# A change to a kernel

A Trainium2 kernel in raw Bass. Each change is traced through the code before it is run; then its result is given, and at the end why.

## The inputs

From the reference program:

~~~python
kernel_name = 'mk_adaln_d2_jaxref_r4_5ddfe7'
~~~

The reference program's inputs, by name, type and shape:

~~~text
L0_attn_x: float32 [16, 512, 256]
L0_attn_Wk: float32 [256, 256]
L0_attn_Wq: float32 [256, 256]
L0_attn_Wv: float32 [256, 256]
L0_attn_Wu: float32 [256, 256]
L0_attn_kln_w: float32 [16]
L0_attn_kln_b: float32 [16]
L0_attn_qln_w: float32 [16]
L0_attn_qln_b: float32 [16]
L0_ffn_w1_w: float32 [1024, 256]
L0_ffn_w1_s: float32 [1024]
L0_ffn_w2_w: float32 [1024, 256]
L0_ffn_w2_s: float32 [1024]
L0_ffn_h1_w: float32 [1024, 1024]
L0_ffn_h1_s: float32 [1024]
L0_ffn_h2_w: float32 [1024, 1024]
L0_ffn_h2_s: float32 [1024]
L0_ffn_w3_w: float32 [256, 1024]
L0_ffn_w3_s: float32 [256]
L0_c: float32 [16, 256]
L0_wmod: float32 [256, 1536]
L1_attn_W_in: float32 [256, 1024]
L1_attn_W_xproj: float32 [512, 96]
L1_attn_W_dt: float32 [64, 512]
L1_attn_b_dt: float32 [512]
L1_attn_A_log: float32 [512, 16]
L1_attn_D: float32 [512]
L1_attn_W_out: float32 [512, 256]
L1_ffn_weight: float32 [256, 256]
L1_ffn_bias: float32 [256]
L1_c: float32 [16, 256]
L1_wmod: float32 [256, 1536]
~~~

## The kernel

This version passes the check below. Parts that the changes do not touch are left out, as marked.

~~~python
from contextlib import ExitStack
import numpy as np
import concourse.bass as bass
from concourse import mybir
F32 = mybir.dt.float32
F32R = mybir.dt.float32r
I32 = mybir.dt.int32
ALU = mybir.AluOpType
ACT = mybir.ActivationFunctionType
AX = mybir.AxisListType
P = 128
D = 256
DC = D // P
T = 512
TT = T // P
HEADS = 16
HS = D // HEADS
HC = P // HS
HID = 1024
HM = HID // P
# ... lines 21 to 24 left out
FT = HM // 2 + 2 * HM + D // P
LN_EXP = "natural_log_exp_and_others"
BC2 = RANK + 2 * NS
# ... lines 28 to 36 stand in the diff
    ctx = ExitStack()
    with ctx:
        def sb(name, shape, dt=F32):
            return ctx.enter_context(nc.sbuf_tensor(name, shape, dt))
        def sem(name):
            s = ctx.enter_context(nc.semaphore(name))
            sems.append(s)
            return s
# ... lines 45 to 56 stand in the diff
        wout = sb("wout", [P, IM, D])
        wdq = sb("wdq", [P, DC, D])
        bc_sel = sb("bc_sel", [P, 2 * NS], F32R)
# ... lines 60 to 63 left out
        s3 = sb("s3", [P, DC])
        ffb = sb("ffb", [P, DC])
# ... lines 66 to 72 stand in the diff
        m1 = sb("m1", [P, 6 * DC])
        m2 = sb("m2", [P, 6 * DC])
        g3 = sb("g3", [P, DC])
        gbias = sb("gbias", [P, DC])
        xn = sb("xn", [P, DC, T])
        xa = sb("xa", [P, DC, T])
# ... lines 79 to 97 left out
        def part(at, *dims):
            n = int(np.prod(dims))
            v = room[:, at - REST:at - REST + n] if at >= REST else kept[:, at:at + n]
            if len(dims) == 1:
                return v
            names = "abcd"[:len(dims)]
            kw = {names[i]: dims[i] for i in range(1, len(dims))}
            return v.rearrange(f"p ({' '.join(names)}) -> p {' '.join(names)}", **kw)
        REST = 7168
        h3 = part(0, DC, T)
# ... lines 108 to 134 stand in the diff
        gate = ln_x
        full = [ln_s[:, 0, :], ln_s[:, 1, :], h_ln[:, 0, :], h_ln[:, 1, :]]
        q_am = sb("q_am", [P, PAIR])
        q_sc = sb("q_sc", [P, PAIR])
        bc_parts = sb("bc_parts", [P, T], F32R)
        ps = ctx.enter_context(nc.psum_tensor("ps", [P, 8, 512], F32))
        def bank(i):
            return ps[:, i, :]
        loaded = sem("loaded")
        set_pe, set_act, set_dve, set_pool = (sem(f"set_{e}") for e in ("pe", "act", "dve", "pool"))
        x_loaded = sem("x_loaded")
        stored = sem("stored")
        mod_ready = sem("mod_ready")
        ln_mean, ln_cent, ln_sq, ln_var, ln_log, ln_rstd, ln_norm, ln_out = (
# ... lines 149 to 161 stand in the diff
        lo_stored = [sem(f"lo_stored{i}") for i in range(2)]
        stage_loaded = [sem(f"stage_loaded{i}") for i in range(3)]
        w_rounded, w_split, w_measured, flag_turned = (sem(n) for n in ("w_rounded", "w_split", "w_measured", "flag_turned"))
        up_done, gate_ready, gated_up, up_rounded, mid_done, gelu_done, hid_split, ffn_added = (
            sem(n) for n in ("up_done", "gate_ready", "gated_up", "up_rounded", "mid_done", "gelu_done", "hid_split", "ffn_added"))
        h_rounded, h_split, att_in = (sem(n) for n in ("h_rounded", "h_split", "att_in"))
        xp_done, xp_copied, xd_done, xd_copied, xd_split, dt_done, dt_min, dt_exp, dt_log, dt_ready, u_ready, acc_init = (
            sem(n) for n in ("xp_done", "xp_copied", "xd_done", "xd_copied", "xd_split", "dt_done", "dt_min", "dt_exp", "dt_log",
# ... lines 170 to 204 left out
        def act_affine(act, dst, k, m, scale, shift):
            act.wait_ge(ln_norm, k)
            for c in range(DC):
                act.activation(dst[:, c, :], ln_x[:, c, :], ACT.Identity, bias=m[:, shift + c:shift + c + 1],
                               scale=m[:, scale + c:scale + c + 1]).then_inc(ln_out, 1)
        QN = 13
        Q_POOL = (3, 12)
        def quant(eng, rows, G, own, n, i):
# ... lines 213 to 215 left out
            if i == 0:
                ins = eng.tensor_reduce(q_am[:, 0:G], rows, AX.X, ALU.max, apply_absolute_value=True)
            elif i == 1:
                ins = eng.tensor_scalar(q_sc[:, 0:G], q_am[:, 0:G], 1.0 / 7.5, 1e-30, ALU.mult, ALU.max)
            elif i == 2:
                ins = eng.reciprocal(q_am[:, 0:G], q_sc[:, 0:G])
            elif i == 3:
                ins = eng.tensor_tensor(y, rows, q_am[:, 0:G, None].to_broadcast([P, G, QB]), ALU.mult)
            elif i == 4:
                ins = eng.tensor_scalar(p2.bitcast(I32), y.bitcast(I32), 0x7F800000, None, ALU.bitwise_and)
            elif i == 5:
                ins = eng.tensor_scalar(p2, p2, 1.0, None, ALU.max)
            elif i == 6:
                ins = eng.scalar_tensor_tensor(t1, p2, 1.5 * 2.0 ** 20, y, ALU.mult, ALU.add)
            elif i == 7:
                ins = eng.scalar_tensor_tensor(t1, p2, -1.5 * 2.0 ** 20, t1, ALU.mult, ALU.add)
            elif i == 8:
                ins = eng.tensor_tensor(t2, t1, y, ALU.subtract)
            elif i == 9:
                ins = eng.scalar_tensor_tensor(t2, t2, 16.0, p2, ALU.mult, ALU.is_ge)
            elif i == 10:
                ins = eng.scalar_tensor_tensor(t2, t2, 0.125, p2, ALU.mult, ALU.mult)
            elif i == 11:
                ins = eng.tensor_tensor(t1, t1, t2, ALU.subtract)
            else:
                ins = eng.tensor_tensor(rows, t1, q_sc[:, 0:G, None].to_broadcast([P, G, QB]), ALU.mult)
            ins.then_inc(own, 1)
        c_t = part(REST + 0, DC, B)
        c_s = part(REST + 64, 2, DC * B)
        wm = [part(REST + 2560 + i * DC * 6 * D, DC, 6 * D) for i in range(2)]
# ... lines 246 to 263 stand in the diff
                sp.dma_start(c_in[:, 1, :], a["c1"]).then_inc(loaded, 16)
                sp.dma_start(wm[0], a["wmod0"]).then_inc(loaded, 16)
                sp.dma_start(wm[1], a["wmod1"]).then_inc(loaded, 16)
# ... lines 267 to 272 stand in the diff
                sp.dma_start(xn[:, :, :], a["x_fm"][0]).then_inc(x_loaded, 16)
                sp.wait_ge(x_loaded, 16)
            @block.scalar
            def _(act):
                act.wait_ge(loaded, 16 * n_set)
                act.activation(c_s, c_in, ACT.Silu).then_inc(set_act, 1)
                act.activation(a_neg[:, :, :].rearrange("p a b -> p (a b)"), a_log, ACT.Exp).then_inc(set_act, 1)
                for i in range(2):
                    act.wait_ge(set_pe, 1 + i)
                    act.activation(mod[i][:, :, :].rearrange("p a b -> p (a b)"), ps[:, i, 0:6 * DC * B], ACT.Copy).then_inc(set_act, 1)
# ... lines 283 to 288 stand in the diff
                pe.wait_ge(set_act, 1)
                for i in range(2):
                    for m in range(6 * DC):
                        for c in range(DC):
                            mm = pe.matmul(ps[:, i, m * B:(m + 1) * B], wm[i][:, c, m * P:(m + 1) * P],
                                           c_s[:, i, c * B:(c + 1) * B], start=(c == 0), stop=(c == DC - 1))
                    mm.then_inc(set_pe, 1)
                pe.wait_ge(set_dve, QN)
# ... lines 297 to 305 left out
            def _(dve):
                dve.wait_ge(loaded, 16 * n_set)
                for i in range(QN):
                    quant(dve, ffw, DC * D // QB, set_dve, 0, i)
                w_h = wqk[:, :, :].rearrange("p c (h s) -> p (c h) s", s=HS)
                G = DC * 2 * D // HS
                dve.tensor_reduce(grp, w_h, AX.X, ALU.add).then_inc(set_dve, 1)
                dve.wait_ge(set_dve, QN + 1)
# ... lines 314 to 324 stand in the diff
                        v = mod[i][:, at:at + DC, :]
                        dve.tensor_scalar(v, v, 1.0, None, ALU.add).then_inc(set_dve, 1)
                        n += 1
                    for j, at in enumerate((GA, GB)):
                        v = mod[i][:, at:at + DC, :].rearrange("p a b -> p (a b)")
                        t = tmp_g[:, j * DC * B:(j + 1) * DC * B]
                        dve.tensor_scalar(t, v, 0.0, 2.0, ALU.is_ge, ALU.mult).then_inc(set_dve, 1)
                        dve.scalar_tensor_tensor(v, v, -1.0, v, ALU.mult, ALU.max).then_inc(set_dve, 1)
                        n += 2
                        dve.wait_ge(set_dve, n)
                        dve.tensor_scalar(v, v, 0.25, None, ALU.max).then_inc(set_dve, 1)
                        n += 1
                        dve.wait_ge(set_dve, n)
                        dve.scalar_tensor_tensor(v, t, -1.0, v, ALU.add, ALU.mult).then_inc(set_dve, 1)
                        n += 1
                        dve.wait_ge(set_dve, n)
        X, Y, Z = 6, 7, 5
        EARLY, SCAN_Q, SCAN_STEP = 4, 41, 7
        def early_h(s):
# ... lines 344 to 350 stand in the diff
                if m >= 2:
                    pe.wait_ge(z_ready, m - 1)
                for c in range(DC):
                    mm = pe.matmul(bank(X + m % 2), win[:, c, DI + m * P:DI + (m + 1) * P], h3[:, c, :], start=(c == 0), stop=(c == DC - 1))
                mm.then_inc(z_done, 1)
        def z_act(act, half):
            for m in (2 * half, 2 * half + 1):
                act.wait_ge(z_done, m + 1)
                act.activation(z_s[:, m, :], bank(X + m % 2), ACT.Silu).then_inc(z_ready, 1)
# ... lines 360 to 363 left out
        def side_pe(pe, q, fin, pre, k_fin, k_pre):
# ... lines 365 to 408 left out
            if pre and q >= SCAN_Q:
                n, at = (q - SCAN_Q) // SCAN_STEP, (q - SCAN_Q) % SCAN_STEP
# ... lines 411 to 435 left out
        def side_act(act, q, fin, pre, k_fin, k_pre):
# ... lines 437 to 466 left out
            if pre and q >= SCAN_Q:
                n, at = (q - SCAN_Q) // SCAN_STEP, (q - SCAN_Q) % SCAN_STEP
# ... lines 469 to 483 left out
        def side_dve(dve, q, fin, pre, k_fin, k_pre):
# ... lines 485 to 517 left out
            if pre and q >= SCAN_Q:
                n, at = (q - SCAN_Q) // SCAN_STEP, (q - SCAN_Q) % SCAN_STEP
# ... lines 520 to 542 left out
        def side_pool(pool, q, fin, pre):
            if fin and 25 <= q < 25 + 2 * QN:
                pair, i = (q - 25) // QN, (q - 25) % QN
                if i in Q_POOL:
                    quant(pool, xd_rows[:, pair, :, :], PAIR, quantised, QN * pair, i)
            if pre and q == SCAN_Q:
                for m in range(IM):
                    pool.wait_ge(u_ready, m + 1)
                    pool.tensor_scalar(acc[:, m, :], acc[:, m, :], d_skip[:, m:m + 1], None, ALU.mult).then_inc(acc_init, 1)
            if pre and q >= SCAN_Q:
                n, at = (q - SCAN_Q) // SCAN_STEP, (q - SCAN_Q) % SCAN_STEP
                if n < EARLY and at in (5, 6):
                    for m in (2 * (at - 5), 2 * (at - 5) + 1):
                        s = IM * n + m
                        pool.wait_ge(y_ready, s + 1)
                        if n == 0:
                            pool.wait_ge(acc_init, m + 1)
                        else:
                            pool.wait_ge(acc_done, s - IM + 1)
                        pool.tensor_tensor(acc[:, m, :], acc[:, m, :], early_h(s), ALU.add).then_inc(acc_done, 1)
# ... lines 563 to 584 left out
        def split_act(act, q):
            t = q // 3
            if t < FT and q % 3 == 0:
                act.wait_ge(stage_loaded[t % 3], 16 * (t // 3 + 1))
                if t >= 3:
                    act.wait_ge(hi_stored[t % 3], 16 * (t // 3))
                act.activation(wring[:, t % 3, :], stage[:, t % 3, :], ACT.Copy).then_inc(w_rounded, 1)
        def split_dve(dve, q):
            t = q // 3
            if t < FT and q % 3 == 1:
                dve.wait_ge(w_rounded, t + 1)
                if t >= 2:
                    dve.wait_ge(lo_stored[t % 2], 16 * (t // 2))
                dve.tensor_tensor(wrest[:, t % 2, :], stage[:, t % 3, :], wring[:, t % 3, :].bitcast(F32), ALU.subtract).then_inc(w_split, 1)
            if t < FT and q % 3 == 2:
                dve.wait_ge(w_split, t + 1)
                dve.tensor_reduce(rest_max[:, t:t + 1], wrest[:, t % 2, :].bitcast(F32), AX.X, ALU.max,
                                  apply_absolute_value=True).then_inc(w_measured, 1)
# ... lines 603 to 605 left out
        def find_flag():
            with nc.Block() as block:
# ... lines 608 to 611 left out
                def _(dve):
                    dve.tensor_reduce(rest_col[:, :], rest_max[:, :], AX.X, ALU.max).then_inc(w_measured, 1)
                    dve.wait_ge(flag_turned, 1)
                    dve.tensor_reduce(rest_one[:, :], bank(0)[0:1, 0:P], AX.X, ALU.max).then_inc(w_measured, 1)
# ... lines 616 to 619 left out
                def _(pe):
                    pe.wait_ge(w_measured, FT + 1)
                    pe.transpose(bank(0)[0:1, 0:P], rest_col[:, :], ident[:, :]).then_inc(flag_turned, 1)
            return nc.values_load(rest_flag[0:1, 0:1], engines=(mybir.EngineType.PE, mybir.EngineType.SP), min_val=0, max_val=1)
# ... lines 624 to 641 stand in the diff
                    if first:
                        split_sync(sp)
                    elif att:
                        first_tiles(sp)
# ... lines 646 to 675 stand in the diff
                        if fin:
                            for half in range(2):
                                z_pe(pe, half)
                        for q in range(STEPS):
                            side_pe(pe, q, *side)
# ... lines 681 to 690 left out
                    for t in range(TT):
                        for c in range(DC):
                            mm = pe.matmul(bank(4 + t // 2)[:, (t % 2) * D:(t % 2 + 1) * D], h_ln[:, c, t * P:(t + 1) * P], wv[:, c, :],
                                           start=(c == 0), stop=(c == DC - 1))
                        mm.then_inc(v_done, 1)
                    for t in range(TT):
                        pe.wait_ge(qk_normed, t + 1)
                        for j in range(4):
# ... lines 699 to 755 stand in the diff
                    if not att:
                        if fin:
# ... lines 758 to 760 left out
                        for q in range(STEPS):
# ... lines 762 to 764 left out
                    for c in range(DC):
                        act.activation(h_ln[:, c, :], ln_x[:, c, :], ACT.Identity, bias=m0[:, SA + c:SA + c + 1],
                                       scale=m0[:, CA + c:CA + c + 1]).then_inc(att_in, 1)
                    if fin:
                        z_act(act, 0)
                    for t in range(TT):
# ... lines 771 to 773 left out
                        act.activation(qk_sq, bank(t), ACT.Square, scale=1.0 / float(np.sqrt(HS))).then_inc(qk_squared, 1)
                        if fin and t == 0:
                            z_act(act, 1)
                    act.preload_act_table_set(LN_EXP)
                    act.wait_ge(qk_summed, TT)
# ... lines 779 to 814 stand in the diff
                    picks = [(att, m0, 0, b), (pre, m1, 1, b - 1), (fin, m2, 1, b - 2)]
                    for on, dst, layer, at in picks:
                        if on:
                            src = mod[layer][:, :, at:at + 1] if isinstance(at, int) else mod[layer][:, :, bass.ds(at, 1)]
                            dve.tensor_copy(dst[:, :], src.rearrange("p a b -> p (a b)")).then_inc(mod_ready, 1)
                            n += 1
                    dve.wait_ge(mod_ready, n)
                    if att:
                        dve.tensor_tensor(g3[:, :], m0[:, GB:GB + DC], s3[:, :], ALU.mult).then_inc(mod_ready, 1)
# ... lines 824 to 835 left out
                    for t in range(TT):
                        dve.wait_ge(qk_squared, t + 1)
                        dve.tensor_reduce(qk_var[:, t, :], qk_sq.rearrange("p (h s) -> p h s", s=HS), AX.X, ALU.add).then_inc(qk_summed, 1)
# ... lines 839 to 841 left out
                    for t in range(TT):
                        if t >= 2:
                            dve.wait_ge(qk_turned, t - 1)
# ... lines 845 to 880 stand in the diff
            first = EARLY if scan else 0
            def shares(n):
# ... lines 883 to 893 left out
            with nc.Block() as block:
# ... lines 895 to 912 left out
                def _(pe):
# ... lines 914 to 930 left out
                    def unit(n):
# ... lines 932 to 940 left out
                        else:
# ... lines 942 to 947 left out
                            src = hid_b if HM <= m < 2 * HM else hid_a
# ... lines 949 to 976 left out
                def _(act):
# ... lines 978 to 997 left out
                    def decay(n):
                        for m in range(IM):
# ... lines 1000 to 1002 left out
                            act.activation(a_bar[:, s % 6, :], dt[:, m, :], ACT.Identity, bias=1.0,
                                           scale=a_neg[:, m, n:n + 1]).then_inc(a_ready, 1)
# ... lines 1005 to 1121 left out
        def one_pass(b, att, fin, pre, has_rest=None):
# ... lines 1123 to 1157 left out
def rows_in(w, chunks):
    return np.ascontiguousarray(w.reshape(chunks, P, -1).transpose(1, 0, 2))
def columns(v):
    return np.ascontiguousarray(v.reshape(-1, P).T)
def kernel(**inputs):
    import concourse.bacc as _bacc
    from concourse.bass_utils import run_bass_kernel_spmd as _run
    g = {k: np.asarray(v) for k, v in inputs.items()}
    x = g["L0_attn_x"]
    B = x.shape[0]
    f = np.float32
    a = {}
    x_fm = x.reshape(B, T, DC, P).transpose(0, 3, 2, 1)
# ... lines 1171 to 1177 stand in the diff
        + [g[f"L0_ffn_{n}_w"].reshape(-1, P, HM, P).transpose(0, 3, 2, 1).reshape(-1, P, HM * P) for n in ("h1", "h2", "w3")])
    a["s1"], a["s2"], a["sh1"], a["sh2"], a["s3"] = (
        columns(g[f"L0_ffn_{n}_s"]) for n in ("w1", "w2", "h1", "h2", "w3"))
    for i in range(2):
        a[f"c{i}"] = rows_in(g[f"L{i}_c"].T, DC).reshape(P, -1)
# ... lines 1183 to 1190 left out
    a["a_log"] = rows_in(g["L1_attn_A_log"], IM).reshape(P, -1)
    a["d_skip"] = columns(g["L1_attn_D"])
    a["ffw"] = rows_in(g["L1_ffn_weight"], DC).reshape(P, -1)
    a["ffb"] = columns(g["L1_ffn_bias"])
    part, col = np.arange(P)[:, None], np.arange(P)[None, :]
# ... lines 1196 to 1204 stand in the diff
        arrays[f"in_{name}"] = np.ascontiguousarray(v)
        aps[name] = nc.dram_tensor(f"in_{name}", v.shape, mybir.dt.from_np(v.dtype), kind="ExternalInput").ap()
    y = nc.dram_tensor("out_fm", (B, P, DC, T), F32, kind="ExternalOutput").ap()
# ... lines 1208 to 1211 left out
~~~

## The check

Each version is built for the chip and then run in the instruction-level simulator with its race detector on. The run must end, and the outputs must be finite and agree with the reference within bounds. A version can fail by a data race, a semaphore race, a deadlock, NaN or inf, wrong values, a read of memory that it has not written, or a refusal by the build. The simulator fills memory that was never written with NaN and refuses most reads of bytes that still belong to an earlier tile.

## Change 1, to the kernel above

~~~diff
--- before.py
+++ after.py
@@ -28,9 +28,11 @@
 QB = 32
 BIG = 1.0e30
 LN_EPS = 1e-5
-TRI = [P * i * (i + 1) // 2 for i in range(TT + 1)]
-CAUSAL = TRI[TT]
-KB_AT = [0, 512, 896, 1152]
+QUADS = 4
+S_GROUPS = [[(3, 0)], [(2, 0), (0, 384)], [(1, 0)]]
+T_GROUPS = [[(0, 0)], [(1, 0), (3, 384)], [(2, 0)]]
+G_WIDTH = [512, 512, 256]
+G_AT = [0, 2048, 4096]
 SA, CA, GA, SB, CB, GB = (DC * i for i in range(6))
 def build(nc, a, y_fm, x2_store=None):
     B = a["x_fm"].shape[0] - 1
@@ -45,12 +47,11 @@
         sems = []
         ident = sb("ident", [P, P])
         mean_mat = sb("mean_mat", [P, P])
-        causal = sb("causal", [P, T])
-        head_mask = sb("head_mask", [P, HC])
-        head_rows = sb("head_rows", [P, DC, P])
+        ident_r = sb("ident_r", [P, P], F32R)
+        causal_r = sb("causal_r", [P, P], F32R)
         wqk = sb("wqk", [P, DC, 2 * D])
         wv = sb("wv", [P, DC, D])
-        wu = sb("wu", [P, DC, D])
+        wu = sb("wu", [P, QUADS, D])
         win = sb("win", [P, DC, 2 * DI])
         wxp = sb("wxp", [P, IM, P])
         wdt = sb("wdt", [P, DI])
@@ -66,7 +67,7 @@
         bdt = sb("bdt", [P, IM])
         a_neg = sb("a_neg", [P, IM, NS])
         d_skip = sb("d_skip", [P, IM])
-        qkw = sb("qkw", [P, 4])
+        qkw = sb("qkw", [P, 8])
         eps = sb("eps", [P, 1])
         mod = [sb(f"mod{i}", [P, 6 * DC, B]) for i in range(2)]
         m0 = sb("m0", [P, 6 * DC])
@@ -108,27 +109,22 @@
         dt = part(1024, IM, T)
         u = part(3072, IM, T)
         acc = part(5120, IM, T)
-        v_win = part(REST, HC, TT, P)
-        v_tok = part(REST + 4096, TT, D)
-        q_mask = part(REST + 5120, 4, T)
-        k_t = part(REST + 7168, DC, T)
-        q_t = part(REST + 8192, DC, T)
-        probs = part(REST + 9216, 2, CAUSAL)
-        probs_t = part(REST + 11776, 2, CAUSAL)
+        k_ver = part(REST, 2, DC, T)
+        q_ver = part(REST + 2048, 2, DC, T)
+        probs = [part(REST + 4096 + G_AT[i], 4, G_WIDTH[i]) for i in range(3)]
+        v_pad = part(REST + 9216, TT, HEADS, 32)
+        row_max = part(REST + 11264, 2, TT, P)
+        o_sb = part(REST + 12288, QUADS, T)
         qk_n = part(REST + 14336, 2, 2 * D)
-        rsum4 = part(REST + 15360, TT, P)
+        o_rec = part(REST + 15360, QUADS, TT, 4)
         qk_sq = part(REST + 15872, 2 * D)
-        rsum_t = qk_sq
-        o_t = [part(REST + 14336, T), part(REST + 9216, T)]
-        rsum_1 = part(REST + 9728, T)
+        o_rep = part(REST + 4096, QUADS, TT, P)
         PAIR = 2 * D // QB
         q_y, q_p, q_t1, q_t2, = (part(REST + 16384 + 512 * i, PAIR, QB) for i in range(4))
         z_s = part(REST + 16384, IM, T)
         xd_rows = part(REST + 18432, 2, PAIR, QB)
         x_dbl = part(REST + 19456, T)
         xd_t = part(REST + 18432, DC, T)
-        sums = sb("sums", [P, TT, HEADS])
-        row_min = sb("row_min", [P, TT * HEADS])
         qk_var = sb("qk_var", [P, TT, 2 * HEADS])
         qk_rstd = sb("qk_rstd", [P, TT, 2 * HEADS])
         h_parts = [v[:, 0:DC, :] for v in hid_b]
@@ -149,13 +145,11 @@
             sem(n) for n in ("ln_mean", "ln_cent", "ln_sq", "ln_var", "ln_log", "ln_rstd", "ln_norm", "ln_out"))
         qk_done, v_done, qk_squared, qk_summed, qk_logged, qk_rstd_ready, v_copied, qk_normed, qk_turned = (
             sem(n) for n in ("qk_done", "v_done", "qk_squared", "qk_summed", "qk_logged", "qk_rstd_ready", "v_copied", "qk_normed", "qk_turned"))
-        first_masked, vwin_clear, kt_ready, qt_ready, q_masked, rsum_clear, v_ready = (
-            sem(n) for n in ("first_masked", "vwin_clear", "kt_ready", "qt_ready", "q_masked", "rsum_clear", "v_ready"))
-        scores_done, min_ready, exp_done, turned, pv_done = (
-            sem(n) for n in ("scores_done", "min_ready", "exp_done", "turned", "pv_done"))
-        evac = [sem(f"evac{i}") for i in range(2)]
-        rsum_ready, rsum_turned, rsum_copied, rsum_spread, o_copied, o_normed, att_out, att_added = (
-            sem(n) for n in ("rsum_ready", "rsum_turned", "rsum_copied", "rsum_spread", "o_copied", "o_normed", "att_out", "att_added"))
+        pads_clear, ones_set, ver_act, ver_dve = (sem(n) for n in ("pads_clear", "ones_set", "ver_act", "ver_dve"))
+        s_done, max_ready, max_turned, q_shifted, st_done, exp_done, p_masked, pv_done = (
+            sem(n) for n in ("s_done", "max_ready", "max_turned", "q_shifted", "st_done", "exp_done", "p_masked", "pv_done"))
+        o_copied, o_turned, o_inverted, o_summed, o_spread, o_normed, att_out, att_added = (
+            sem(n) for n in ("o_copied", "o_turned", "o_inverted", "o_summed", "o_spread", "o_normed", "att_out", "att_added"))
         w_loaded = [sem(f"w_loaded{i}") for i in range(3)]
         rest_loaded = [sem(f"rest_loaded{i}") for i in range(2)]
         hi_stored = [sem(f"hi_stored{i}") for i in range(3)]
@@ -246,18 +240,19 @@
         c_in = part(REST + 128, 2, DC * B)
         a_log = part(REST + 256, IM * NS)
         qk_in = part(REST + 384, 4)
+        pair_cols = part(REST + 388, 4)
+        causal_in = part(REST + 2080, P)
         grp = part(REST + 400, DC * 2 * D // HS)
         ffw = part(REST + 1024, DC * D // QB, QB)
         tmp_g = part(REST + 1536, 2 * 2 * DC * B)
         sel_in = part(REST + 2048, 2 * NS)
-        SETUP_LOADS = [(ident, "ident"), (mean_mat, "mean_mat"), (causal, "causal"), (head_mask, "head_mask"),
-                       (head_rows, "head_rows"), (wqk, "wqk"), (wv, "wv"), (wu, "wu"),
+        SETUP_LOADS = [(ident, "ident"), (mean_mat, "mean_mat"), (wqk, "wqk"), (wv, "wv"), (wu, "wu"),
                        (win, "win"), (wxp, "wxp"), (wdt, "wdt"), (wout, "wout"), (s1, "s1"), (s2, "s2"), (sh1, "sh1"),
                        (sh2, "sh2"), (s3, "s3"), (ffb, "ffb"), (bdt, "bdt"), (d_skip, "d_skip")]
         def whole(t):
             return t[tuple(slice(None) for _ in t.shape)]
         with nc.Block() as block:
-            n_set = len(SETUP_LOADS) + 8
+            n_set = len(SETUP_LOADS) + 10
             @block.sync
             def _(sp):
                 sp.dma_start(c_in[:, 0, :], a["c0"]).then_inc(loaded, 16)
@@ -267,6 +262,8 @@
                 sp.dma_start(a_log, a["a_log"]).then_inc(loaded, 16)
                 sp.dma_start(sel_in, a["bc_sel"]).then_inc(loaded, 16)
                 sp.dma_start(qk_in, a["qk_ln"]).then_inc(loaded, 16)
+                sp.dma_start(pair_cols, a["pair_cols"]).then_inc(loaded, 16)
+                sp.dma_start(causal_in, a["causal"]).then_inc(loaded, 16)
                 sp.dma_start(ffw.rearrange("p a b -> p (a b)"), a["ffw"]).then_inc(loaded, 16)
                 for t, name in SETUP_LOADS:
                     sp.dma_start(whole(t), a[name]).then_inc(loaded, 16)
@@ -283,6 +280,8 @@
                 act.wait_ge(set_pe, 3)
                 act.activation(wdq[:, :, :], ps[:, 2:2 + DC, 0:D], ACT.Copy).then_inc(set_act, 1)
                 act.activation(bc_sel[:, :], sel_in, ACT.Copy).then_inc(set_act, 1)
+                act.activation(ident_r[:, :], ident[:, :], ACT.Copy).then_inc(set_act, 1)
+                act.activation(causal_r[:, :], causal_in, ACT.Copy).then_inc(set_act, 1)
             @block.tensor
             def _(pe):
                 pe.wait_ge(loaded, 16 * n_set)
@@ -314,11 +313,16 @@
                 dve.tensor_scalar(grp, grp, 1.0 / HS, None, ALU.mult).then_inc(set_dve, 1)
                 dve.wait_ge(set_dve, QN + 2)
                 dve.tensor_tensor(w_h, w_h, grp[:, :, None].to_broadcast([P, G, HS]), ALU.subtract).then_inc(set_dve, 1)
-                dve.tensor_scalar(qkw[:, 0:2], qk_in[:, 0:2], -1.0 / float(np.sqrt(HS)), None, ALU.mult).then_inc(set_dve, 1)
-                dve.tensor_copy(qkw[:, 2:4], qk_in[:, 2:4]).then_inc(set_dve, 1)
+                for p in range(2):
+                    dve.tensor_scalar(qkw[:, 4 * p:4 * p + 2], qk_in[:, 0:2], pair_cols[:, p:p + 1], 1.0 / float(np.sqrt(HS)),
+                                      ALU.mult, ALU.mult).then_inc(set_dve, 1)
+                    dve.tensor_scalar(qkw[:, 4 * p + 2:4 * p + 4], qk_in[:, 2:4], pair_cols[:, p:p + 1], None, ALU.mult).then_inc(set_dve, 1)
+                dve.wait_ge(set_dve, QN + 7)
+                for p in range(2):
+                    dve.tensor_tensor(qkw[:, 4 * p + 3:4 * p + 4], qkw[:, 4 * p + 3:4 * p + 4], pair_cols[:, 2 + p:3 + p], ALU.add).then_inc(set_dve, 1)
                 dve.wait_ge(set_act, 2)
                 dve.tensor_scalar(a_neg[:, :, :], a_neg[:, :, :], -1.0, None, ALU.mult).then_inc(set_dve, 1)
-                n = QN + 6
+                n = QN + 10
                 for i in range(2):
                     dve.wait_ge(set_act, 3 + i)
                     for at in (CA, CB):
@@ -344,7 +348,8 @@
             return hb[:, 1 + s % 4, :]
         def early_a(s):
             return hb[:, 5 + s % 3, :]
-        STEPS = TT * (HEADS + 2)
+        STEPS = 72
+        SLOTS = 3 * (QUADS + 1)
         BACK_N = 2 * P
         def z_pe(pe, half):
             for m in (2 * half, 2 * half + 1):
@@ -624,18 +629,15 @@
         def part_a(b, att, fin, pre, ks, first=False):
             k_fin, k_pre = ks
             side = (fin, pre, k_fin, k_pre)
-            busy = SCAN_Q // TT if pre else STEPS
-            def qk_columns(act, t):
-                act.wait_ge(qk_turned, t + 1)
-                src = bank(t).rearrange("p (j n) -> p j n", j=4)
-                act.activation(q_t[:, :, t * P:(t + 1) * P], src[:, 0:DC, :], ACT.Identity, bias=qkw[:, 1:2], scale=qkw[:, 0:1]).then_inc(qt_ready, 1)
-                act.activation(k_t[:, :, t * P:(t + 1) * P], src[:, DC:2 * DC, :], ACT.Identity, bias=qkw[:, 3:4], scale=qkw[:, 2:3]).then_inc(kt_ready, 1)
-            def copy_turned(eng, g, j, copy):
-                eng.wait_ge(turned, TT * g + j + 1)
-                if g >= 2:
-                    eng.wait_ge(pv_done, TT * (g - 2) + j + 1)
-                n = T - j * P
-                copy(probs_t[:, g % 2, KB_AT[j]:KB_AT[j] + n], bank(2 + j % 2)[:, 0:n]).then_inc(evac[j % 2], 1)
+            def turned_in(i):
+                return ps[:, 0:4, i * D:(i + 1) * D].rearrange("p t (c n) -> p t c n", c=DC)
+            def turned_out(ver, p):
+                return ver[:, p, :, :].rearrange("p c (t n) -> p t c n", t=TT)
+            def halves(k, i):
+                s = 2 * k + i
+                return range(STEPS * s // (2 * SLOTS), STEPS * (s + 1) // (2 * SLOTS))
+            def heads_of(quad):
+                return [quad // 2 * HC + 2 * g + quad % 2 for g in range(4)]
             with nc.Block() as block:
                 @block.sync
                 def _(sp):
@@ -646,30 +648,26 @@
                     side_sync(sp, b, fin)
                 @block.gpsimd
                 def _(pool):
-                    if att:
-                        pool.memset(v_win.rearrange("p a b c -> p (a b c)"), 0.0).then_inc(vwin_clear, 1)
-                        pool.memset(rsum4, 0.0).then_inc(rsum_clear, 1)
-                        pool.wait_ge(vwin_clear, 1)
-                        pool.wait_ge(v_copied, 2)
-                    def head(h):
-                        w = h % HC
-                        if h >= HC:
-                            pool.wait_ge(pv_done, TT * (h - HC + 1))
-                        pool.tensor_copy(v_win[:, w, :, w * HS:(w + 1) * HS], v_tok[:, :, h * HS:(h + 1) * HS]).then_inc(v_ready, 1)
-                        if h < 3:
-                            return
-                        if h == 3:
-                            pool.wait_ge(qt_ready, TT)
-                        if h >= 4:
-                            pool.wait_ge(scores_done, TT * (h - 3))
-                        pool.tensor_scalar(q_mask[:, h % 4, :], q_t[:, h // HC, :], head_mask[:, w:w + 1], None,
-                                           ALU.mult).then_inc(q_masked, 1)
-                    for h in range(3 if att else 0):
-                        head(h)
-                    for q in range(STEPS):
-                        if att and q % TT == 0 and q // TT + 3 < HEADS:
-                            head(q // TT + 3)
-                        side_pool(pool, q, fin, pre)
+                    if not att:
+                        for q in range(STEPS):
+                            side_pool(pool, q, fin, pre)
+                        return
+                    pool.memset(v_pad.rearrange("p a b c -> p (a b c)"), 0.0).then_inc(pads_clear, 1)
+                    pool.memset(row_max.rearrange("p a b c -> p (a b c)"), 0.0).then_inc(pads_clear, 1)
+                    pool.wait_ge(pads_clear, 1)
+                    pool.memset(v_pad[:, :, :, HS:HS + 1], 1.0).then_inc(ones_set, 1)
+                    def causal_probs(quad, u):
+                        for j, at in T_GROUPS[u]:
+                            pool.wait_ge(exp_done, 3 * quad + u + 1)
+                            blk = probs[u][:, :, at:at + P]
+                            pool.affine_select(blk, blk, [[0, 4], [1, P]], ALU.is_ge, 0.0, base=0, channel_multiplier=-1).then_inc(p_masked, 1)
+                    for k in range(SLOTS):
+                        for q in halves(k, 0):
+                            side_pool(pool, q, fin, pre)
+                        if k >= 3:
+                            causal_probs(k // 3 - 1, k % 3)
+                        for q in halves(k, 1):
+                            side_pool(pool, q, fin, pre)
                 @block.tensor
                 def _(pe):
                     if not att:
@@ -699,57 +697,87 @@
                             mm = pe.transpose(bank(t)[:, j * P:(j + 1) * P], qk_n[:, t % 2, j * P:(j + 1) * P], ident[:, :])
                         mm.then_inc(qk_turned, 1)
                     pe.wait_ge(v_copied, 2)
-                    pe.wait_ge(kt_ready, TT)
-                    for h in range(HEADS + 2):
-                        if h < HEADS:
-                            if h < 3:
-                                pe.wait_ge(first_masked, h + 1)
-                            else:
-                                pe.wait_ge(q_masked, h - 2)
-                        for j in range(TT):
-                            if h < HEADS:
-                                n = TT * h + j
-                                if n >= 2:
-                                    pe.wait_ge(exp_done, n - 1)
-                                pe.matmul(bank(n % 2)[:, 0:(j + 1) * P], q_mask[:, h % 4, j * P:(j + 1) * P],
-                                          k_t[:, h // HC, 0:(j + 1) * P], start=True, stop=True).then_inc(scores_done, 1)
-                            if 1 <= h <= HEADS:
-                                g = h - 1
-                                if j == 0:
-                                    pe.wait_ge(exp_done, TT * h)
-                                if j >= 2:
-                                    pe.wait_ge(evac[j % 2], 2 * g + 1)
-                                elif g >= 1:
-                                    pe.wait_ge(evac[j % 2], 2 * g)
-                                for i in range(j, TT):
-                                    mm = pe.transpose(bank(2 + j % 2)[:, (i - j) * P:(i - j + 1) * P],
-                                                      probs[:, g % 2, TRI[i] + j * P:TRI[i] + (j + 1) * P], ident[:, :])
-                                mm.then_inc(turned, 1)
-                            if h >= 2:
-                                g = h - 2
-                                c, w = g // HC, g % HC
-                                if j == 0:
-                                    pe.wait_ge(v_ready, g + 1)
-                                if j == 0 and g == HC:
-                                    pe.wait_ge(o_copied, 1)
-                                pe.wait_ge(evac[j % 2], 2 * g + 1 + j // 2)
-                                pe.matmul(bank(4)[:, j * P:T], v_win[:, w, j, :], probs_t[:, g % 2, KB_AT[j]:KB_AT[j] + T - j * P],
-                                          start=(w == 0 and j == 0), stop=(w == HC - 1 and j == TT - 1)).then_inc(pv_done, 1)
-                            side_pe(pe, TT * h + j, *side)
-                            if (h, j) == (HEADS, 2):
-                                pe.wait_ge(rsum_ready, 1)
-                                for i in range(TT):
-                                    mm = pe.transpose(bank(0)[:, i * P:(i + 1) * P], rsum4[:, i, :], ident[:, :])
-                                mm.then_inc(rsum_turned, 1)
-                            if (h, j) == (HEADS + 1, 1):
-                                pe.wait_ge(rsum_copied, 1)
-                                for c in range(DC):
-                                    pe.matmul(bank(1 - c), head_rows[:, c, :], rsum_t, start=True, stop=True).then_inc(rsum_spread, 1)
-                    for c in range(DC):
-                        pe.wait_ge(o_normed, c + 1)
+                    pe.wait_ge(ver_act, 2)
+                    pe.wait_ge(ver_dve, 2)
+                    def scores(quad, u):
+                        c, p = quad // 2, quad % 2
+                        if u == 0 and quad >= 1:
+                            pe.wait_ge(q_shifted, quad)
+                        elif quad >= 1:
+                            pe.wait_ge(exp_done, 3 * (quad - 1) + u)
+                        elif u >= 1:
+                            pe.wait_ge(max_ready, u)
+                        for i, at in S_GROUPS[u]:
+                            w = (i + 1) * P
+                            for g in range(4):
+                                r = slice(32 * g, 32 * g + 32)
+                                pe.matmul(bank(g)[:, at:at + w], q_ver[r, p, c, i * P:(i + 1) * P], k_ver[r, p, c, 0:w], start=True, stop=False)
+                            for g in range(4):
+                                mm = pe.matmul(bank(g)[:, at + i * P:at + w], ident_r[:, :], causal_r[:, :], start=False, stop=True)
+                        mm.then_inc(s_done, 1)
+                    def scores_turned(quad, u):
+                        c, p = quad // 2, quad % 2
+                        if quad + 1 < QUADS:
+                            pe.wait_ge(max_ready, 3 * (quad + 1) + u + 1)
+                        elif u >= 1:
+                            pe.wait_ge(exp_done, 3 * quad + u)
+                        if u == 0:
+                            pe.wait_ge(q_shifted, quad + 1)
+                        for j, at in T_GROUPS[u]:
+                            w = T - j * P
+                            for g in range(4):
+                                r = slice(32 * g, 32 * g + 32)
+                                mm = pe.matmul(bank(g)[:, at:at + w], k_ver[r, p, c, j * P:(j + 1) * P], q_ver[r, p, c, j * P:T], start=True, stop=True)
+                        mm.then_inc(st_done, 1)
+                    def turn_max(quad):
+                        pe.wait_ge(max_ready, 3 * (quad + 1))
+                        if quad >= 1:
+                            pe.wait_ge(exp_done, 3 * quad)
+                        for i in range(TT):
+                            mm = pe.transpose(bank(0)[:, i * P:(i + 1) * P], row_max[:, quad % 2, i, :], ident[:, :])
+                        mm.then_inc(max_turned, 1)
+                    def values(quad, u):
+                        pe.wait_ge(p_masked, 4 * quad + (1, 3, 4)[u])
+                        if u == 0 and quad >= 1:
+                            pe.wait_ge(o_copied, quad)
+                        for j, at in T_GROUPS[u]:
+                            w = T - j * P
+                            for g, h in enumerate(heads_of(quad)):
+                                mm = pe.matmul(bank(4)[32 * g:32 * g + 32, j * P:T], v_pad[:, j, h, :], probs[u][:, g, at:at + w],
+                                               start=(j == 0), stop=(j == 2))
+                        mm.then_inc(pv_done, 1)
+                    pe.wait_ge(ones_set, 1)
+                    for k in range(SLOTS):
+                        quad, u = k // 3, k % 3
+                        if quad < QUADS:
+                            scores(quad, u)
+                        for q in halves(k, 0):
+                            side_pe(pe, q, *side)
+                        if k >= 4:
+                            values((k - 1) // 3 - 1, (k - 1) % 3)
+                        if quad >= 1:
+                            scores_turned(quad - 1, u)
+                        for q in halves(k, 1):
+                            side_pe(pe, q, *side)
+                        if u == 2 and quad < QUADS:
+                            turn_max(quad)
+                    values(QUADS - 1, 2)
+                    pe.wait_ge(exp_done, 3 * QUADS)
+                    for quad in range(QUADS):
+                        pe.wait_ge(o_copied, quad + 1)
+                        for i in range(TT):
+                            mm = pe.transpose(bank(quad)[:, i * P:(i + 1) * P], o_sb[:, quad, i * P:(i + 1) * P], ident[:, :])
+                    mm.then_inc(o_turned, 1)
+                    pe.wait_ge(o_summed, 1)
+                    for quad in range(QUADS):
+                        for i in range(TT):
+                            mm = pe.transpose(bank(quad)[:, i * P:(i + 1) * P], o_rep[:, quad, i, :], ident[:, :])
+                        mm.then_inc(o_spread, 1)
+                    for quad in range(QUADS):
+                        pe.wait_ge(o_normed, quad + 1)
                         for m in range(DC):
-                            mm = pe.matmul(bank(2 + m), wu[:, c, m * P:(m + 1) * P], o_t[c], start=(c == 0), stop=(c == DC - 1))
-                            if c == DC - 1:
+                            mm = pe.matmul(bank((4, 0)[m]), wu[:, quad, m * P:(m + 1) * P], o_sb[:, quad, :], start=(quad == 0), stop=(quad == QUADS - 1))
+                            if quad == QUADS - 1:
                                 mm.then_inc(att_out, 1)
                 @block.scalar
                 def _(act):
@@ -779,36 +807,35 @@
                     act.activation(qk_rstd[:, :, :], qk_var[:, :, :], ACT.Ln, bias=eps[:, 0:1]).then_inc(qk_logged, 1)
                     act.wait_ge(qk_logged, 1)
                     act.activation(qk_rstd[:, :, :], qk_rstd[:, :, :], ACT.Exp, scale=-0.5).then_inc(qk_rstd_ready, 1)
+                    act.wait_ge(pads_clear, 1)
                     for i in range(2):
                         act.wait_ge(v_done, 2 * (i + 1))
-                        act.activation(v_tok[:, 2 * i:2 * i + 2, :], bank(4 + i).rearrange("p (t n) -> p t n", t=2),
+                        act.activation(v_pad[:, 2 * i:2 * i + 2, :, 0:HS], bank(4 + i).rearrange("p (t h d) -> p t h d", t=2, d=HS),
                                        ACT.Copy).then_inc(v_copied, 1)
-                    for t in range(TT):
-                        qk_columns(act, t)
-                    for h in range(HEADS + 2):
-                        for j in range(TT):
-                            if h < HEADS:
-                                n = TT * h + j
-                                if n == TT * (HC + 2):
-                                    act.wait_ge(pv_done, TT * HC)
-                                    act.activation(o_t[0], bank(4), ACT.Copy).then_inc(o_copied, 1)
-                                act.wait_ge(min_ready, n + 1)
-                                if h >= 2 and j == 0:
-                                    act.wait_ge(turned, TT * (h - 1))
-                                act.activation(probs[:, h % 2, TRI[j]:TRI[j + 1]], bank(n % 2)[:, 0:(j + 1) * P], ACT.Exp,
-                                               bias=row_min[:, n:n + 1], scale=-1.0,
-                                               accum_out=sums[:, j, h:h + 1]).then_inc(exp_done, 1)
-                            if 1 <= h <= HEADS and j in ((0, 1, 2) if h >= busy else (1, 2)):
-                                copy_turned(act, h - 1, j, act.copy)
-                            side_act(act, TT * h + j, *side)
-                            if (h, j) == (HEADS, 3):
-                                act.wait_ge(rsum_turned, 1)
-                                act.activation(rsum_t, bank(0), ACT.Copy).then_inc(rsum_copied, 1)
-                            if (h, j) == (HEADS + 1, 2):
-                                act.wait_ge(rsum_spread, 2)
-                                act.activation(rsum_1, bank(0), ACT.Copy).then_inc(rsum_copied, 1)
+                    act.wait_ge(qk_turned, TT)
+                    act.activation(turned_out(q_ver, 0), turned_in(0), ACT.Identity, bias=qkw[:, 1:2], scale=qkw[:, 0:1]).then_inc(ver_act, 1)
+                    act.activation(turned_out(k_ver, 1), turned_in(1), ACT.Identity, bias=qkw[:, 7:8], scale=qkw[:, 6:7]).then_inc(ver_act, 1)
+                    def exp_probs(quad, u):
+                        act.wait_ge(st_done, 3 * quad + u + 1)
+                        if quad >= 1:
+                            act.wait_ge(pv_done, 3 * (quad - 1) + u + 1)
+                        act.activation(probs[u], ps[:, 0:4, 0:G_WIDTH[u]], ACT.Exp).then_inc(exp_done, 1)
+                    def copy_out(quad):
+                        act.wait_ge(pv_done, 3 * (quad + 1))
+                        act.activation(o_sb[:, quad, :], bank(4), ACT.Copy).then_inc(o_copied, 1)
+                    def side_steps(k, i):
+                        for q in halves(k, i):
+                            side_act(act, q, *side)
                             if first:
-                                split_act(act, TT * h + j)
+                                split_act(act, q)
+                    for k in range(SLOTS):
+                        side_steps(k, 0)
+                        if k >= 6 and k % 3 == 0:
+                            copy_out(k // 3 - 2)
+                        if k >= 3:
+                            exp_probs(k // 3 - 1, k % 3)
+                        side_steps(k, 1)
+                    copy_out(QUADS - 1)
                 @block.vector
                 def _(dve):
                     n = 0
@@ -845,36 +872,46 @@
                         dve.tensor_tensor(qk_n[:, t % 2, :].rearrange("p (h s) -> p h s", s=HS),
                                           bank(t).rearrange("p (h s) -> p h s", s=HS),
                                           qk_rstd[:, t, :, None].to_broadcast([P, 2 * HEADS, HS]), ALU.mult).then_inc(qk_normed, 1)
-                    dve.wait_ge(qt_ready, TT)
-                    for h in range(3):
-                        dve.tensor_scalar(q_mask[:, h, :], q_t[:, 0, :], head_mask[:, h:h + 1], None, ALU.mult).then_inc(first_masked, 1)
-                    for h in range(HEADS + 2):
-                        for j in range(TT):
-                            if h < HEADS:
-                                n = TT * h + j
-                                dve.wait_ge(scores_done, n + 1)
-                                w = (j + 1) * P
-                                dve.tensor_tensor_reduce(bank(n % 2)[:, 0:w], bank(n % 2)[:, 0:w], causal[:, T - w:T], 1.0, 3.0e38,
-                                                         ALU.add, ALU.min, row_min[:, n:n + 1]).then_inc(min_ready, 1)
-                            if 1 <= h <= HEADS and j in ((3,) if h >= busy else (0, 3)):
-                                copy_turned(dve, h - 1, j, dve.tensor_copy)
-                            side_dve(dve, TT * h + j, *side)
-                            if (h, j) == (HEADS + 1, 2):
-                                dve.wait_ge(rsum_spread, 2)
-                                dve.wait_ge(o_copied, 1)
-                                dve.tensor_tensor(o_t[0], o_t[0], bank(1), ALU.mult).then_inc(o_normed, 1)
+                    dve.wait_ge(qk_turned, TT)
+                    dve.tensor_scalar(turned_out(k_ver, 0), turned_in(1), qkw[:, 2:3], qkw[:, 3:4], ALU.mult, ALU.add).then_inc(ver_dve, 1)
+                    dve.tensor_scalar(turned_out(q_ver, 1), turned_in(0), qkw[:, 4:5], qkw[:, 5:6], ALU.mult, ALU.add).then_inc(ver_dve, 1)
+                    dve.wait_ge(pads_clear, 2)
+                    def find_max(quad, u):
+                        p = quad % 2
+                        dve.wait_ge(s_done, 3 * quad + u + 1)
+                        for i, at in S_GROUPS[u]:
+                            cols = row_max[:, p, i, :].rearrange("p (g r) -> p g r", r=32)[:, :, HS * (1 - p)]
+                            ins = dve.tensor_reduce(cols, ps[:, 0:4, at:at + (i + 1) * P], AX.X, ALU.max, negate=True)
+                        ins.then_inc(max_ready, 1)
+                    def shift_q(quad):
+                        c, p = quad // 2, quad % 2
+                        dve.wait_ge(max_turned, quad + 1)
+                        dve.tensor_tensor(q_ver[:, p, c, :], q_ver[:, p, c, :], bank(0), ALU.add).then_inc(q_shifted, 1)
+                    def side_steps(k, i):
+                        for q in halves(k, i):
+                            side_dve(dve, q, *side)
                             if first:
-                                split_dve(dve, TT * h + j)
-                        if h == HEADS - 1:
-                            dve.wait_ge(exp_done, TT * HEADS)
-                            dve.wait_ge(rsum_clear, 1)
-                            dve.reciprocal(rsum4[:, :, 0:HEADS], sums[:, :, :]).then_inc(rsum_ready, 1)
-                    dve.wait_ge(pv_done, TT * HEADS)
-                    dve.wait_ge(rsum_copied, 2)
-                    dve.tensor_tensor(o_t[1], bank(4), rsum_1, ALU.mult).then_inc(o_normed, 1)
+                                split_dve(dve, q)
+                    for k in range(SLOTS):
+                        if k // 3 < QUADS:
+                            find_max(k // 3, k % 3)
+                        side_steps(k, 0)
+                        side_steps(k, 1)
+                        if k % 3 == 2 and k // 3 < QUADS:
+                            shift_q(k // 3)
+                    dve.wait_ge(o_turned, 1)
+                    sums = ps[:, 0:4, :].rearrange("p a (t g r) -> p a t g r", t=TT, r=32)[:, :, :, :, HS]
+                    dve.reciprocal(o_rec, sums).then_inc(o_inverted, 1)
+                    dve.wait_ge(o_inverted, 1)
+                    dve.wait_ge(pv_done, 3 * QUADS)
+                    dve.tensor_copy(o_rep.rearrange("p a t (g r) -> p (a t g) r", r=32),
+                                    o_rec.rearrange("p a t g -> p (a t g)")[:, :, None].to_broadcast([P, 16 * QUADS, 32])).then_inc(o_summed, 1)
+                    for quad in range(QUADS):
+                        dve.wait_ge(o_spread, quad + 1)
+                        dve.tensor_tensor(o_sb[:, quad, :], o_sb[:, quad, :], bank(quad), ALU.mult).then_inc(o_normed, 1)
                     for m in range(DC):
                         dve.wait_ge(att_out, m + 1)
-                        dve.scalar_tensor_tensor(xa[:, m, :], bank(2 + m), m0[:, GA + m:GA + m + 1], xn[:, m, :], ALU.mult,
+                        dve.scalar_tensor_tensor(xa[:, m, :], bank((4, 0)[m]), m0[:, GA + m:GA + m + 1], xn[:, m, :], ALU.mult,
                                                  ALU.add).then_inc(att_added, 1)
         UNITS = 3 * HM + DC
         def part_b(b, ffn, scan, k_ffn, k_next, has_rest):
@@ -1171,7 +1208,9 @@
     a["x_fm"] = np.concatenate([x_fm, np.zeros((1,) + x_fm.shape[1:], f)])
     a["wqk"] = rows_in(np.concatenate([g["L0_attn_Wq"].T, g["L0_attn_Wk"].T], axis=1), DC)
     a["wv"] = rows_in(g["L0_attn_Wv"].T, DC)
-    a["wu"] = rows_in(g["L0_attn_Wu"].T, DC)
+    wu = np.zeros((2, 2, 4, 32, D), f)
+    wu[:, :, :, :HS] = g["L0_attn_Wu"].T.reshape(2, 4, 2, HS, D).transpose(0, 2, 1, 3, 4)
+    a["wu"] = rows_in(wu.reshape(4 * P, D), 4)
     up = np.stack([g[f"L0_ffn_w{i}_w"].reshape(HM, P, DC, P).transpose(0, 3, 2, 1) for i in (1, 2)], axis=2)
     a["wffn"] = np.concatenate(
         [up.reshape(HM // 2, 2, P, HM * P // 2).transpose(0, 2, 1, 3).reshape(HM // 2, P, HM * P)]
@@ -1196,9 +1235,9 @@
     a["ident"] = (part == col).astype(f)
     a["bc_sel"] = ((part == RANK + np.arange(2 * NS)) | (part == BC2 + np.arange(2 * NS))).astype(f)
     a["mean_mat"] = np.full((P, P), 1.0 / D, f)
-    a["causal"] = np.concatenate([np.zeros((P, T - P), f), (col > part).astype(f) * f(BIG)], axis=1)
-    a["head_mask"] = (part // HS == np.arange(HC)[None, :]).astype(f)
-    a["head_rows"] = np.stack([((col // HS + HC * c) == part).astype(f) for c in range(DC)], axis=1)
+    a["causal"] = (col > part).astype(f) * f(-BIG)
+    r = np.arange(P) % 32
+    a["pair_cols"] = np.stack([r < HS, r >= HS, r == HS, r == 0], axis=1).astype(f)
     nc = _bacc.Bacc("TRN2", target_bir_lowering=False, num_devices=1)
     arrays, aps = {}, {}
     for name, v in a.items():
~~~

### Trace

1. The diff, hunk by hunk.
- Constants: `TRI`, `CAUSAL`, `KB_AT` go; `QUADS`, `S_GROUPS`, `T_GROUPS`, `G_WIDTH`, `G_AT` come.
- Tensors: `causal`, `head_mask`, `head_rows` go; `ident_r`, `causal_r` (F32R) come; `wu` becomes [P,4,D], `qkw` [P,8].
- Attention parts of `room` are laid out again; `sums`, `row_min` go.
- Semaphores are replaced.
- Setup: two more loads (`n_set` +10), two ACT copies, eight `qkw` columns, `n = QN + 10`.
- `STEPS = 72`, `SLOTS = 15`; helpers `halves`, `heads_of`, `turned_in`, `turned_out`.
- Pool: zero pads, ones column, causal select. PE: row-tiled scores, turned scores, max transpose, values, normalisation. ACT: versions, exp, copy out. DVE: versions, max, shift, reciprocal.
- Host: padded `wu`, new `causal`, `pair_cols`.

2. Setup counts. Loads outside the list were c0, c1, two wm, a_log, bc_sel, qk_ln, ffw = 8; with `pair_cols` and `causal` 10, as `n_set` says. `set_dve`: the subtract is QN+3, the loop adds four to QN+7, which is waited on; two adds reach QN+9, `a_neg` QN+10, equal to `n`. `set_act` gains its two increments at the end, so `3 + i` still names the mod copies. Counts agree.

3. Setup space. `qk_in` 384..388, `pair_cols` 388..392, `grp` 400..464. `causal_in` is 2080..2208, after `sel_in` at 2048. Does `sel_in` reach past 2080? Its length is 2·NS; the definition of NS is left out, and the printed layout places the new part right after 32 columns. The next part, `wm`, starts at 2560. Nothing printed shows an overlap.

4. Room layout from REST: `k_ver` 0..2048, `q_ver` ..4096, `probs` 4096..6144, 6144..8192, 8192..9216, `v_pad` ..11264, `row_max` ..12288, `o_sb` ..14336, `qk_n` ..15360, `o_rec` ..15424, `qk_sq` 15872..16384. Only `o_rep` (4096..6144) overlaps, on `probs[0]`. Its write follows `dve.wait_ge(pv_done, 3 * QUADS)`, so PE's last read is finished, and Pool's and ACT's writes precede that. The old attention parts covered the same range. SBUF overall shrinks: about 904 words leave, 772 come.

5. Versions of q and k. Partition 32g+16p+d of chunk c is head 8c+2g+p, matching `heads_of`. For p=0 rows r<16 carry data; k row 16 gets bias 1 from `pair_cols[:, 2]`, q row 16 is 0. For p=1 data rows are 16..31 and k row 0 is 1. `row_max` columns sit at `HS * (1 - p)`: 16 and 0. Each matches the constant row, and the other columns stay zero from the memset; DVE waits `pads_clear` 2. All four version slices are written and PE waits `ver_act` 2 and `ver_dve` 2.

6. Could ACT and DVE collide here? After `qk_turned` TT, ACT reads `turned_in(0)` (columns 0..256 of banks 0-3) and DVE reads `turned_in(1)` (columns 256..512 of the same banks), with no order between them. The Trainium skill's PSUM page says that on the chip even two reads by different engines in one bank and quadrant raise a collision. Both accesses only read, at disjoint columns, so there is no memory race in the ordinary sense. Whether the simulator reports two reads is not settled by the printed lines; this remains open.

7. Banks 0-3, slot by slot. Slot 0: `scores(0,0)`, `max_ready` 1, then `scores(0,1)` waits for 1. Slot 2 ends with `turn_max(0)` after `max_ready` 3; DVE `shift_q(0)` gives `q_shifted` 1. Slot 3: `scores(1,0)` waits `q_shifted` 1; `find_max` gives 4; `scores_turned(0,0)` waits `max_ready` 4; ACT exp gives `exp_done` 1; slot 4's `scores(1,1)` waits for 1. `turn_max(1)` waits `exp_done` 3. Slot 12: quad 3 turned waits `q_shifted` 4, then `exp_done` 10 and 11. Every reuse is ordered.

8. Accumulation bits. In `S_GROUPS[1]` the (2,0) block gets its mask matmul on columns 256..384 before (0,384) starts and clears the bank. The mask for (0,384) lands on 384..512. Row tile g of the 32-row q and k matmuls always writes bank g, so two of these row tiles never share a bank. In `values`, j=0 starts all 512 columns in each of four 32-partition quadrants; the PSUM page makes the zero region bank × written quadrants, so the four starts do not disturb one another. j=1, 3, 2 then add. The F32R operands are written by ACT as F32R, as `bc_sel` is.

9. Probabilities. Widths: j=0 512; j=1 384 plus j=3 128; j=2 256: these equal `G_WIDTH`. `affine_select` keeps col − partition ≥ 0, query not before key. `p_masked` per quad is 1, 2, 1, and PE waits 4·quad + (1, 3, 4). Exp of the next quad waits `pv_done` 3(quad−1)+u+1. Unmasked entries go through exp but are replaced by 0; normalised 16-wide heads keep them finite.

10. Does any slot order deadlock? Slot 6: PE `scores(2,0)` needs `shift_q(1)` of DVE slot 5; `values(0,2)` needs Pool's mask in slot 5; ACT `copy_out(0)` needs `pv_done` 3 from that; then `exp_probs(1,0)` needs `st_done` 4, issued afterwards by PE. Slot 7's `values(1,0)` needs `o_copied` 1, already issued. Last: slot 14 issues `values(3,1)`, then `values(3,2)` after the loop, and `copy_out(3)` follows. `halves` covers 0..71 once on all four engines. The interiors of the side functions are mostly left out; their step order is kept. No cycle appears.

11. `v_pad`: ACT writes columns 0:16 after `pads_clear` 1, Pool writes column 16 after the same value: disjoint bytes. PE waits `v_copied` 2 and `ones_set` 1. Columns 17..31 are zero.

12. Normalisation. Transposed `o_sb` puts sums at column 32g+16; `o_rec` is 4×4×4, `o_rep` copies it 32 times, the second transpose goes back. PE rewrites banks only after `o_summed`. Output banks 4 and 0: bank 4 was evacuated (`o_copied` 4), bank 0 read before `o_normed` 1. Host `wu` is ordered c, p, g, r with zero pad rows, matching quad = 2c+p.

13. Forecast. Counts, banks and layouts close. The riskiest new access is the rewrite of banks 0-3 by `scores_turned`, closed by its `max_ready` and `exp_done` waits; the open doubt is the read beside read of step 6. A pass is the likelier result, with a bank conflict the main alternative.

Verdict before the run: it passes the check (chance of passing: 69 in 100).

### Result

The version failed with a data race.

~~~text
PsumBankConflict: PSUM bank conflict (core 0): Activation READ(ps) and the earlier DVE READ(ps) both use PSUM bank 0, partitions 0-31, and nothing orders them: the earlier instruction is DVE instruction #57 and engine Activation is only synchronized with DVE instructions through #55.
Prior Instruction I-1061 : DVE TensorScalarPtr out=[dt.float32@room_set+3072:[[19968, 128], [128, 4], [512, 2], [1, 128]]] in=[dt.float32@ps_set:[[4096, 128], [512, 4], [1, 256]], dt.float32@qkw_set+4:[[8, 128], [1, 1]], dt.float32@qkw_set+5:[[8, 128], [1, 1]]] op0=AluOpType.mult reverse0=False op1=AluOpType.add reverse1=False apply_transpose=False is_tensor_scalar_addr=False is_scalar_tensor_tensor=False is_tensor_tensor_scan=False negate_second_output=False  update:S[ver_dve]++1
Current Instruction I-932 : ACT Activation wait:S[qk_turned]>=4 out=[dt.float32@room_set+2048:[[19968, 128], [128, 4], [512, 2], [1, 128]]] in=[dt.float32@ps_set:[[4096, 128], [512, 4], [1, 256]], dt.float32@qkw_set+1:[[8, 128], [1, 1]], dt.float32@qkw_set:[[8, 128], [1, 1]], 0] func=ActivationFunctionType.Identity  update:S[ver_act]++1
~~~

## Trying a fix

Step 6 found this fault: Activation I-932 and DVE I-1061 both read `ps` bank 0 after `qk_turned`, unordered. Both engines' second reads clash likewise. ACT must wait for `ver_dve` 2 before its first read; that covers all four pairs, while DVE can read during the `v_pad` copies.

~~~diff
--- before.py
+++ after.py
@@ -814,4 +814,5 @@
                                        ACT.Copy).then_inc(v_copied, 1)
                     act.wait_ge(qk_turned, TT)
+                    act.wait_ge(ver_dve, 2)
                     act.activation(turned_out(q_ver, 0), turned_in(0), ACT.Identity, bias=qkw[:, 1:2], scale=qkw[:, 0:1]).then_inc(ver_act, 1)
                     act.activation(turned_out(k_ver, 1), turned_in(1), ACT.Identity, bias=qkw[:, 7:8], scale=qkw[:, 6:7]).then_inc(ver_act, 1)
~~~

`ver_dve` reaches 2 only when both DVE reads of banks 0-3 have finished, so neither ACT read can meet them. DVE needs only `qk_turned` 4 there, so no cycle arises, and no count or space changes. Later ACT and DVE reads of these banks are separated through PE. The remaining risk is a hidden fault further on, such as the row-tiled scores, the strided `v_pad` writes or the left-out side steps. Chance of passing: 77 in 100.

The patched version passed the check.

The run bears out that the two engines' reads of `ps` banks 0 to 3 lacked an order, and the wait cures it. It gives up the overlap of ACT's two version reads with DVE's two, though `act.wait_ge(ver_dve, 2)` leaves the `v_pad` copies free to run beside DVE. The risks named in the forecast did not show in the simulator; the patched version was not run on a chip.

## Why change 1 failed

The rule comes from the message, and the Trainium skill's PSUM page agrees: two engines on one bank and quadrant need an order, reads against reads included. Disjoint columns do not lift it.

In the old code only ACT read the turned columns of these banks, in `qk_columns`; DVE then took `q_t` from SBUF.

A chip could be harmed where the reads overlap in time: that page measured such read pairs raising the collision and mostly returning wrong data.

The trace in hindsight. Step 6 reached the right lines and the right page, then left the point open, and step 13 forecast a pass. It wrote that ACT reads `turned_in(0)` and DVE reads `turned_in(1)` "at disjoint columns". That is false as a description of both accesses. DVE's second line is `dve.tensor_scalar(turned_out(q_ver, 1), turned_in(0), ...`, and ACT's second is `turned_out(k_ver, 1), turned_in(1)`, so each engine reads both halves, and the reported pair reads identical columns.

The page that step 6 cited counts reads against reads, so that rule together with the two identical waits for `qk_turned` was reason enough to forecast a conflict before the run. Step 13's statement that the banks close was false for the same reason.

Step 9's claim that exp stays finite rests on normalisation weights whose values are not printed; the patched version shows no trouble there in the simulator. The recounted sums of steps 2, 4 and 7 hold.

To carry over. When a change splits the evacuation of PSUM between ScalarE and VectorE, list the banks and quadrants that each touches after their common wait; two unordered reads of one bank and quadrant are already a conflict, whatever the columns.
